# A change to a kernel

A Trainium2 kernel in raw Bass. Each change is traced through the code before it is run; then its result is given, and at the end why.

## The inputs

From the reference program:

~~~python
kernel_name = 'mk_lm_tower_d2_tok_ids256_r4_230e69'
~~~

The reference program's inputs, by name, type and shape:

~~~text
x: int32 [2, 1024]
L0_tok_W: float32 [50257, 64]
L0_attn_Wq: float32 [64, 64]
L0_attn_Wkv: float32 [128, 64]
L0_attn_Wproj: float32 [64, 64]
L0_attn_bproj: float32 [64]
L0_ffn_ln1_w: float32 [64]
L0_ffn_ln2_w: float32 [64]
L0_ffn_wq: float32 [64, 64]
L0_ffn_wk: float32 [32, 64]
L0_ffn_wv: float32 [32, 64]
L0_ffn_wo: float32 [64, 64]
L0_ffn_router_w: float32 [8, 64]
L0_ffn_w1: float32 [8, 170, 64]
L0_ffn_w2: float32 [8, 64, 170]
L0_ffn_w3: float32 [8, 170, 64]
L1_attn_u_w: float32 [192, 64]
L1_attn_u_b: float32 [192]
L1_attn_v_w: float32 [192, 64]
L1_attn_v_b: float32 [192]
L1_attn_o_w: float32 [64, 192]
L1_attn_o_b: float32 [64]
L1_attn_t_w: float32 [64, 64]
L1_attn_t_b: float32 [64]
L1_attn_pos_w: float32 [8, 1]
L1_attn_pos_b: float32 [8]
L1_attn_rpe_lw: float32 [3, 8, 8]
L1_attn_rpe_lb: float32 [3, 8]
L1_attn_out_w: float32 [192, 8]
L1_attn_out_b: float32 [192]
L1_ffn_weight: float32 [64, 64]
L1_ffn_bias: float32 [64]
~~~

## The kernel

This version passes the check below. Parts that the changes do not touch are left out, as marked.

~~~python
from contextlib import ExitStack
import numpy as np
# ... lines 3 to 9 stand in the diff
ACT = mybir.ActivationFunctionType
AXX = mybir.AxisListType.X
P = 128
B, N, C = 2, 1024, 64
NT = N // P
H1 = 8
NH, NKV, HD = 4, 2, 16
NE, HID = 8, 170
NPAIR = NE // 2
# ... lines 19 to 22 left out
L = N // 2
# ... lines 24 to 26 left out
V_TILES = (0, 2, 1, 3, 4, 6, 5, 7)
STREAM_WINDOW = (1, 2, 0)
NU = L // 2 // P
NM = L // P
NK = L // P
CONSTANTS = {n: i + 1 for i, n in enumerate(("geo_zero", "geo_ones", "va1_ones", "va2_zero", "va2_ones", "wst_zero",
                                             "wpc_zero"))}
NORMS = {"var1": 1, "var2": 2, "msq2": 3, "var2b_hi": 4, "var2b_lo": 5, "var3": 6, "var3b": 7, "var4": 8,
         "std1": 1, "std2": 2, "rms2": 3, "rms2b_hi": 4, "rms2b_lo": 5, "std3": 6, "rms3b": 7, "std4": 8}
EARLY_AF = 5
GR = R + 1
NEG = -1.0e30
NTERM = 6
Q_SLOTS = ((1, 4, 1), (4, 6, 1), (0, 1, 1))
K_SLOTS = ((0, 5, 2), (1, 6, 4), (3, 4, 1))
MROW = HD * NTERM
# ... lines 43 to 50 stand in the diff
SUMMED = ALL_PAIRS - 2
DUOS = {(n, n3): None for n in range(ALL_PAIRS) for n3 in range(3)}
DUOS[4, 1], DUOS[5, 1] = 0, 1
# ... lines 54 to 56 left out
TOP_UNITS = [(0, 0, (0, 1, 2, 3)), (0, 1, (0, 1)), (0, 1, (2, 3)), (1, 1, (0, 1)), (1, 1, (2, 3)), (1, 0, (0, 1, 2, 3))]
# ... lines 58 to 66 left out
ROW_ITEMS = [row_items(c, heads) for _, c, heads in TOP_UNITS]
COL_UNITS = [(0, 0, 0), (0, 0, 1), (0, 1, 0), (0, 1, 1), (1, 1, 0), (1, 1, 1), (1, 0, 0), (1, 0, 1)]
TOP_OF = [0, 0, 1, 2, 3, 4, 5, 5]
COL_STEPS = [(k, j) for k, (_, c, _) in enumerate(COL_UNITS) for j in range(4 * c + 4)]
# ... lines 71 to 84 left out
RING_BANKS = (0, 1, 6)
RING_BESIDE = (2, 2, 2, 2, 2, 3, 0, 3, 1, 3, 2, 2, 3, 1, 3, 1, 2, 2, 3, 1, 3, 3, 2, 1,
               0, 2, 1, 3, 0, 3, 1, 1, 2, 0, 0, 2, 2, 1, 0, 0, 1, 1, 3, 3, 1, 0, 0, 12)
# ... lines 88 to 97 stand in the diff
ORDER = list(RING[:COLS_FROM])
_todo = list(RING[COLS_FROM:])
# ... lines 100 to 111 left out
RING_ORDER = [x for x in ORDER if x[0] not in ("cols", "pv", "norm")]
RING_LAST = {bank: max(n for n in range(len(RING_ORDER)) if RING_BANKS[n % 3] == bank) + 1 for bank in RING_BANKS}
WCOLS = {}
_at = 0
for _n, _w in (("q1", P), ("kv1", 2 * P), ("proj1", P), ("q2", P), ("q2r", P), ("k2", 64), ("k2r", 64), ("v2", 64),
               ("wo2", P), ("v3", 2 * D1), ("u3", 2 * D1), ("o3", 3 * P), ("t3", P), ("w4", P),
               ("bproj", P), ("ub", 2 * D1), ("vb", 2 * D1), ("ob", P), ("tb", P), ("b4", P), ("ln2", P),
               ("ln1", 1), ("mask_c", P), ("mask_k", 16), ("eidx", P), ("enum", P)):
# ... lines 120 to 122 left out
RCOLS = {}
_at = 0
for _n, _w in (("lag", 2 * P), ("ones", P), ("l0", P), ("l1", P), ("l2", P), ("pw", 1), ("pb", 1), ("b0", 1), ("b1", 1),
               ("b2", 1), ("outw", NW * D1), ("alt", NM * 2)):
    RCOLS[_n] = (_at, _at + _w)
    _at += _w
# ... lines 129 to 139 stand in the diff
    shape[dim] = n
    return v.broadcast_to(shape)
def build(nc, idx, emb, pe, wpack, rpack, epack, ident, bfc, rope, tm, tu, tk, out):
    with ExitStack() as ctx:
        def sb(name, shape, dt=F32):
            return ctx.enter_context(nc.sbuf_tensor(name, shape, dt))
        def sem(name):
            return ctx.enter_context(nc.semaphore(name))
        ps = ctx.enter_context(nc.psum_tensor("ps", [P, 8, 512], F32))
# ... lines 149 to 152 left out
        idt = sb("idt", [P, P])
        bfc_s = sb("bfc_s", [P, 4 * P + B * NPAIR * P], BF16)
        arena = sb("arena", [P, 2 * NT * N])
# ... lines 156 to 158 left out
        xc = sb("xc", [P, NT, B, C])
        sq = sb("sq", [P, NT, B, C])
        x1 = sb("x1", [P, NT, B, C])
        xT = sb("xT", [P, N])
        st = sb("st", [P, 12, NT * B])
        rw = sb("rw", [P, 8, NT * B * NE])
        def W(name, lo=0, hi=None):
            a, b = WCOLS[name]
            return w[:, a + lo:(b if hi is None else a + hi)]
        def RP(name):
            a, b = RCOLS[name]
            return rp[:, a:b]
# ... lines 171 to 179 stand in the diff
            a = 3 * P + (b * NPAIR + pr) * P
            return bfc_s[:, a:a + P]
        def plan(region, *parts):
            at, views = 0, []
            for shape, dt in parts:
                cols = int(np.prod(shape)) // (2 if dt == BF16 else 1)
                v = region[:, at:at + cols]
                at += cols
                v = v if dt == F32 else v.bitcast(dt)
                names = ["a", "b", "c", "d"][:len(shape)]
                if len(shape) > 1:
                    v = v.rearrange("p (%s) -> p %s" % (" ".join(names), " ".join(names)),
                                    **dict(zip(names[1:], shape[1:])))
                views.append(v)
# ... lines 194 to 207 stand in the diff
        gt2 = sb("gt2", [P, P])
        af = sb("af", [P, NK, 2, NW, D1])
        afx = sb("afx", [P, 2, NW, D1])
        cbd = sb("cbd", [P, 144])
# ... lines 212 to 214 left out
        mrow = sb("mrow", [48, 2, P], BF16)
        mpc = sb("mpc", [P, 2, 48], BF16)
        wpc = sb("wpc", [P, NT, 3, 32], BF16)
        unused = sb("unused", [1, 16])
# ... lines 219 to 228 stand in the diff
        kr, krest = kr_[:, 0:512], kr_[:, 512:N]
# ... lines 230 to 236 stand in the diff
        def S(name):
            if name not in names:
                names[name] = sem(name)
            return names[name]
        def mm(o, l, r, start=True, stop=True, **kw):
            return nc.tensor.matmul(o, l, r, start=start, stop=stop, **kw)
        block = ctx.enter_context(nc.Block())
        @block.sync
        def _(sp):
            sp.dma_start(idx_s[:], idx).then_inc(ld_idx, 16)
            sp.dma_start(rp[:], rpack).then_inc(ld_rp, 16)
            sp.dma_start(idt[:], ident).then_inc(ld_id, 16)
            sp.dma_start(pe_s[:], pe).then_inc(ld_pe, 16)
            sp.dma_start(w[:], wpack).then_inc(ld_w, 16)
            sp.dma_start(rope_s[:], rope).then_inc(ld_rope, 16)
            for c in range(2):
                sp.dma_start(rope_k[64 * c:64 * c + 64], rope[0:64, :, c * 512:(c + 1) * 512]).then_inc(ld_rope, 16)
            sp.dma_start(bfc_s[:], bfc).then_inc(ld_bf, 16)
            at = 3 * P + B * NPAIR * P
            for b in range(B):
                sp.dma_start(kst[MROW:KROWS, b * NKV:b * NKV + NKV].rearrange("p g t -> p (g t)").rearrange("p (n t) -> p n t", t=P),
                             spread(bfc[0:65:32, at:at + P], 1, NKV * N // P)).then_inc(ld_ones, 16)
            for a, (lo, hi) in enumerate(SLICES):
                sp.wait_ge(gathered[a], 16 * B * (hi - lo))
# ... lines 261 to 271 stand in the diff
                             pieces_q[c][at:at + 16].rearrange("p n t -> p (n t)")).then_inc(S("stacks%d" % done), 16)
            def stack_k(b, c, g, done):
                at = 64 * c + 16 * (b * NKV + g)
                sp.dma_start(kst[0:MROW, b * NKV + g, c * 512:(c + 1) * 512],
                             pieces_k[at:at + 16].rearrange("p n t -> p (n t)")).then_inc(S("stacks%d" % done), 16)
            sp.wait_ge(S("q_pieces"), 1)
            sp.wait_ge(S("copies"), 1)
            stack_q(0, 0, 0, 0)
            stack_q(0, 0, 1, 0)
            sp.wait_ge(S("k_pieces"), 1)
# ... lines 282 to 299 left out
            for m, (b, c, heads) in enumerate(TOP_UNITS):
# ... lines 301 to 303 left out
                lo, n = b * NH + heads[0], len(heads)
# ... lines 305 to 311 left out
        def _(pool):
            def step(ins):
                chain[0] += 1
                ins.then_inc(pool_chain, 1)
                pool.wait_ge(pool_chain, chain[0])
# ... lines 317 to 326 left out
            nc.gpsimd.memset(geo[:], 0.0).then_inc(S("constants"), 1)
            pool.wait_ge(S("constants"), CONSTANTS["geo_zero"])
            nc.gpsimd.memset(geo[:, 0, :, R:R + 1], 2.0).then_inc(S("constants"), 1)
            nc.gpsimd.memset(va1[:, :, P:P + 1], 1.0).then_inc(S("constants"), 1)
            pool.wait_ge(S("qmin"), 1)
            nc.gpsimd.memset(va2[:], 0.0).then_inc(S("constants"), 1)
            pool.wait_ge(S("constants"), CONSTANTS["va2_zero"])
            nc.gpsimd.memset(va2[:, :, :, :, HD:HD + 1], 1.0).then_inc(S("constants"), 1)
            for a, (lo, hi) in enumerate(SLICES):
                pool.wait_ge(gathered[a], 16 * B * (hi - lo))
            pool.wait_ge(S("constants"), CONSTANTS["va2_ones"])
            def duplicate(n):
# ... lines 339 to 363 stand in the diff
                nc.gpsimd.memset(wpc[:], 0.0).then_inc(S("constants"), 1)
                pool.wait_ge(ld_w, 16)
                bias = W("ub", 0, 4 * D1).rearrange("p (x b c) -> p x b c", x=2, b=B)[0:96, :, 0]
                left = xc[0:96].rearrange("p j b c -> p (j b c)")[:, 0:2 * D1].rearrange("p (x c) -> p x c", x=2)
                pool.wait_ge(S("constants"), CONSTANTS["wpc_zero"])
# ... lines 369 to 375 left out
            def top_pieces(m):
                _, c, heads = TOP_UNITS[m]
# ... lines 378 to 389 left out
            def diagonal(n):
# ... lines 391 to 394 left out
                lo = step_from(n)
# ... lines 396 to 406 left out
                    diagonal(x)
            pool.wait_ge(S("powers"), 1)
# ... lines 409 to 414 stand in the diff
                for pr in range(NPAIR):
                    n = t * NPAIR + pr
# ... lines 417 to 420 left out
                    if pr == 0:
                        nc.gpsimd.tensor_copy(z, zp_[:, n % 2, :]).then_inc(S("zsum"), 1)
# ... lines 423 to 436 left out
                nc.gpsimd.tensor_tensor(dst[:, 0], p1[:, 0], p1[:, 1], ALU.subtract).then_inc(S("part"), 1)
                nc.gpsimd.tensor_tensor(dst[:, 1], p2[:, 0], p2[:, 1], ALU.add).then_inc(S("part"), 1)
# ... lines 439 to 442 left out
        def _(pe):
# ... lines 444 to 458 left out
            def keep_warm(n, bank):
                for _ in range(n):
                    mm(ps[:, bank], ident_b, bfc_s[:, 0:512])
# ... lines 462 to 529 left out
            for x, name in enumerate(("k2", "k2r")):
                for c in range(2):
                    ins = mm(ps[64 * c:64 * c + 64, 6 + x], W(name), xT[:, c * 512:(c + 1) * 512],
                             tile_position=(0, 64 * c), skip_group_check=True)
# ... lines 534 to 561 left out
            def score_rows(m, n):
                b, c, _ = TOP_UNITS[m]
                i, heads, key0, wd, part = ROW_ITEMS[m][n]
                for group in STACKS_OF.get((m, n), ()):
                    pe.wait_ge(S("stacks%d" % group), STACKED[group])
                bank = ring_bank()
# ... lines 568 to 574 left out
            def top_transpose(m):
                n = 12 * len(TOP_UNITS[m][2])
                pe.wait_ge(S("top_pieces"), m + 1)
                bank = ring_bank()
                mm(ps[0:n, bank, 0:P], mpc[:, m % 2, 0:n], ident_b).then_inc(S("ring"), 1)
            def score_cols(n):
# ... lines 581 to 588 left out
                lo, bank = step_from(n), 2 + 2 * (n % 2)
# ... lines 590 to 593 left out
            def weighted(pair):
                k, _ = COL_STEPS[2 * pair]
# ... lines 596 to 603 left out
                for x in range(2):
                    n = 2 * pair + x
                    j = COL_STEPS[n][1]
                    lo = 0 if j == 1 else step_from(n)
                    for y in range(2):
                        g = 2 * x + y
                        ins = mm(ps[32 * g:32 * g + 32, 7, lo:512], va2[:, j, b, hp, :], pt[:, n % PT_SLOTS, y, lo:512],
                                 start=(j < 2), stop=(j >= 4 * c + 2), tile_position=(0, 32 * g))
                ins.then_inc(S("pv"), 1)
# ... lines 613 to 619 stand in the diff
                    for hp in range(2):
                        ins = mm(ps[:, bank, j * P + hp * 64:j * P + hp * 64 + 64], yT[:, (k + hp) % 4, j * P:(j + 1) * P], E("ii"))
                ins.then_inc(S("ring"), 1)
            def token_transposes(c):
                for b in range(B):
                    pe.wait_ge(S("ring_read"), RING_ORDER.index(("y", b, c)) + 1)
                bank = ring_bank()
# ... lines 627 to 646 stand in the diff
                bank = ring_bank()
                for j in range(4):
                    ins = mm(ps[:, bank, j * P:(j + 1) * P], xT[:, (4 * c + j) * P:(4 * c + j + 1) * P], W("wo2"))
                ins.then_inc(S("ring"), 1)
            for at, (kind, x, y) in enumerate(ORDER):
# ... lines 652 to 662 left out
                    y_transposes(x, y)
                elif kind == "yT":
# ... lines 665 to 676 stand in the diff
                b, hf = TILES[t]
                n = u_at[0]
                u_at[0] += 1
                if n < 2:
# ... lines 681 to 694 stand in the diff
                b, hf = TILES[t]
                if n == 0:
                    pe.wait_ge(S("wst"), 1)
# ... lines 698 to 706 stand in the diff
                pr = order[n][1]
                if n >= 2:
                    pe.wait_ge(S("zpair"), n - 1)
                pe.wait_ge(S("gated"), 3 * n + 2)
# ... lines 711 to 714 left out
            def down_rest(n):
                pr = order[n][1]
                for k in range(2):
                    r = k ^ (n % 2)
                    ins = mm(ps[64 * k:64 * k + 64, 5 + n % 2], E("w2r", pr * P + 64 * k, pr * P + 64 * k + 64)[64 * r:64 * r + 64],
                             gh[64 * r:64 * r + 64, n % GSLOTS, 2, :], start=False, stop=True,
                             tile_position=(64 * r, 64 * k), skip_group_check=True)
# ... lines 722 to 730 left out
            def weight_transposes(a, bank):
                pe.wait_ge(S("wpc"), 3 if a == 1 else 6)
                for j in range(4 * a, 4 * a + 4):
                    ins = mm(ps[0:96, bank, (j % 4) * P:(j % 4 + 1) * P], wpc[:, j].rearrange("p q e -> p (q e)"), ident_b)
                ins.then_inc(S("wT"), 1)
            def experts_out(t):
                b, hf = TILES[t]
# ... lines 738 to 744 left out
            def last_experts_out():
                for x in range(3):
# ... lines 747 to 750 left out
                    for j in range(4):
                        z = zp_[:, (SUMMED + x - 1) % 2, j * P:(j + 1) * P] if x else zacc[1][:, j * P:(j + 1) * P]
                        ins = mm(ps[:, 0, j * P + 64:j * P + 128], z, E("ii"), start=(x == 0 and j == 0), stop=x == 2,
                                 skip_group_check=True)
                ins.then_inc(S("moe"), 1)
            order = [(t, pr) for t in range(4) for pr in range(NPAIR)]
            for n, (t, pr) in enumerate(order):
                for n3 in range(3):
                    up(t, pr, n3)
# ... lines 760 to 778 stand in the diff
            transposes(x1, 2, S("n3"), S("T3"))
            def uv(n):
                tile = V_TILES[n] if n < NT else n - NT
                at = (tile // 4) * L + (1 - tile // 2 % 2) * (L // 2) + tile % 2 * P
                bank = 4 + 2 * (n % 2) if n < NT else 6
# ... lines 784 to 860 left out
        def _(act):
            chain = [0]
            def step(ins):
                chain[0] += 1
                ins.then_inc(act_chain, 1)
                act.wait_ge(act_chain, chain[0])
# ... lines 867 to 877 left out
            def next_function(func):
                nc.scalar.activation(unused[:, loads[0]:loads[0] + 1], idt[0:1, 0:1], func)
                loads[0] += 1
            act.wait_ge(ld_id, 16)
            next_function(ACT.Sqrt)
            def first_squares(a):
                lo, hi = SLICES[a]
# ... lines 885 to 942 left out
            def piece(n, value, pcs, slots, part, src):
# ... lines 944 to 966 left out
            nc.scalar.copy(afx[:, 0], af[:, 0, 0]).then_inc(S("af_done"), 1)
            def y_copy(k):
                act.wait_ge(S("pv"), UNIT_END[k] // 2)
                if k >= 4:
                    b, c, _ = COL_UNITS[k - 4]
                    act.wait_ge(S("ring"), RING_ORDER.index(("y", b, c)) + 1)
                nc.scalar.copy(yT[:, k % 4], ps[:, 7]).then_inc(S("yT"), 1)
            act.wait_ge(S("ring_read"), RING_ORDER.index(("top", 0, 0)) + 1)
            act.dma_start(qst[MROW:KROWS, 0, 0:NH], mrow[0:12 * NH, 0]).then_inc(S("top_rows0"), 16)
            for n, (k, j) in enumerate(COL_STEPS):
# ... lines 977 to 984 stand in the diff
                nc.scalar.activation(pt[:, n % PT_SLOTS, :, lo:512], ps[:, bank:bank + 2, lo:512], ACT.Exp,
                                     scale=HD ** -0.5).then_inc(S("exp_done"), 1)
                if n - 4 in UNIT_END[:-1]:
                    y_copy(UNIT_END.index(n - 4))
# ... lines 989 to 998 stand in the diff
            def router_exp(a):
                act.wait_ge(S("lmax"), 2 - a)
                half = slice(64 * a, 64 * a + 64)
                nc.scalar.activation(rw[:, 1, half], rw[:, 0, half], ACT.Exp).then_inc(S("lexp"), 1)
            second_squares(1)
# ... lines 1004 to 1010 stand in the diff
            for n in range(ALL_PAIRS):
                for n3 in range(3):
                    m = 3 * n + n3
                    act.wait_ge(S("up"), m + 1)
# ... lines 1015 to 1027 stand in the diff
                        for d in (2 * DUOS[n, n3], 2 * DUOS[n, n3] + 1):
                            act.wait_ge(S("wbp"), d + 1)
# ... lines 1030 to 1035 stand in the diff
                    nc.scalar.copy(wst[0:96, 512:N], ps[0:96, 6]).then_inc(S("wst"), 1)
            next_function(ACT.Sqrt)
            squares(3, xc, (1, 0))
            act.wait_ge(S("mean_squares"), NORMS["var3"])
            nc.scalar.activation(st[:, 3], st[:, 2], ACT.Sqrt).then_inc(S("roots"), 1)
            next_function(ACT.Silu)
            act.wait_ge(S("T3"), 1)
            nc.scalar.copy(xT[:, 0:L // 2], ps[:, 2, 0:L // 2][:, ::-1]).then_inc(S("xT3_lo"), 1)
            nc.scalar.copy(xT[:, L // 2:L], ps[:, 2, L // 2:L]).then_inc(S("xT3_lo"), 1)
# ... lines 1045 to 1048 left out
            for n in range(2 * NT):
                act.wait_ge(S("uv"), n + 1)
                bank = 4 + 2 * (n % 2) if n < NT else 6
# ... lines 1052 to 1080 left out
        def _(dve):
            V = nc.vector
            chain = [0]
            def step(ins):
                chain[0] += 1
                ins.then_inc(dve_chain, 1)
                dve.wait_ge(dve_chain, chain[0])
# ... lines 1088 to 1099 left out
            def half3(t, a):
                return t[:, 4 * a:4 * a + 4].rearrange("p j b c -> p (j b) c")
            def half2(t, a):
                return t[:, 4 * a:4 * a + 4].rearrange("p j b c -> p (j b c)")
            def halfj(t, a):
                return t[:, 4 * a:4 * a + 4].rearrange("p j b c -> p j (b c)")
            def hst(k, a):
                return st[:, k, 8 * a:8 * a + 8]
# ... lines 1108 to 1147 left out
            def embed(a):
                lo, hi = SLICES[a]
# ... lines 1150 to 1156 left out
            def first_sums(a):
                lo, hi = SLICES[a]
# ... lines 1159 to 1233 left out
            dve.wait_ge(S("roots"), NORMS["std2"])
            step(V.reciprocal(st[:, 4], st[:, 3]))
            step(V.tensor_tensor(st[:, 5], st[:, 4], st[:, 4], ALU.mult))
            step(V.tensor_tensor(st[:, 5], st[:, 5], st[:, 1], ALU.mult))
            V.tensor_scalar(st[:, 5], st[:, 5], 1.0 / C, 1e-6, ALU.mult, ALU.add).then_inc(S("mean_squares"), 1)
            step(V.tensor_tensor(flat3(x1), flat3(xc), per_token(st[:, 4]), ALU.mult))
# ... lines 1240 to 1252 stand in the diff
                V.tensor_tensor(dst, ps[:, banks], tables[0], ALU.mult).then_inc(S("rope_read"), 1)
                dve.wait_ge(S("qk2"), 2 * n + 2)
                V.tensor_tensor(rest, ps[:, banks + 1], tables[1], ALU.mult).then_inc(S("rope_read"), 1)
                dve.wait_ge(S("rope_read"), 2 * n + 2)
                V.tensor_tensor(dst, dst, rest, ALU.add).then_inc(S("rotated"), 1)
            def rest_of(value, x, pcs, slots, rest):
                dve.wait_ge(S("rounded"), value)
                V.tensor_tensor(rest, x, pcs[:, slots[0][0]], ALU.subtract).then_inc(S("rest"), 1)
            def last_piece(value, pcs, slots, rest, done):
                dve.wait_ge(S("rounded"), value)
                V.tensor_tensor(pcs[:, slots[2][0]], rest, pcs[:, slots[1][0]], ALU.subtract).then_inc(done, 1)
            turn(0, 4, qr[:, 0:512], tmp[:, 0:512], [rope_s[:, x, 0:512] for x in range(2)])
            turn(1, 6, kr, krest, [rope_k[:, x] for x in range(2)])
            rest_of(1, qr[:, 0:512], pieces_q0, Q_SLOTS, tmp[:, 0:512])
            rest_of(2, kr, pieces_k, K_SLOTS, krest)
# ... lines 1268 to 1274 stand in the diff
            def reduce_rows(n, m, item):
                i, heads, _, wd, part = ROW_ITEMS[m][item]
                at = heads[0] - TOP_UNITS[m][2][0]
                src = ps[:, RING_BANKS[n % 3], 0:len(heads) * wd].rearrange("p (h t) -> p h t", t=wd)
                V.tensor_reduce(top_view(m, part)[:, at:at + len(heads), i], src, AXX, ALU.max, negate=True).then_inc(S("ring_read"), 1)
            def divide(n, b, c):
                y = ps[:, RING_BANKS[n % 3]].rearrange("p (j h d) -> p j h d", j=4, h=NH)
                at = 16 * (2 * b + c)
# ... lines 1283 to 1285 left out
                V.tensor_tensor(sq[:, 4 * c:4 * c + 4, b, :].rearrange("p j (h d) -> p j h d", d=HD), y[:, :, :, 0:HD],
                                spread(dn, 3, HD), ALU.mult).then_inc(S("ring_read"), 1)
            def norm_sums(a):
# ... lines 1289 to 1306 stand in the diff
                    last_piece(6, pieces_q1, Q_SLOTS, tmp[:, 512:N], S("q_pieces"))
                dve.wait_ge(S("ring"), n + 1)
                if kind == "rows":
                    reduce_rows(n, x, y)
                    if y == len(ROW_ITEMS[x]) - 1 and TOP_UNITS[x][1] == 1:
                        cols = 4 * len(TOP_UNITS[x][2])
                        dve.wait_ge(S("ring_read"), n + 1)
                        V.tensor_tensor(rw[:, x, 16:16 + cols], rw[:, x, 0:cols], rw[:, x, 16:16 + cols],
                                        ALU.min).then_inc(S("top_all"), 1)
                elif kind == "top":
# ... lines 1317 to 1319 left out
                    V.tensor_copy(mrow[0:rows, x % 2], ps[0:rows, bank, 0:P]).then_inc(S("ring_read"), 1)
                elif kind == "y":
                    divide(n, x, y)
                elif kind == "yT":
# ... lines 1324 to 1335 stand in the diff
            each = lambda v: spread(v, 2, NE)
            def logit_rests(a):
                g = slice(8 * a, 8 * a + 8)
                dve.wait_ge(S("logits"), 2 - a)
                step(V.tensor_reduce(st[:, 5, g], lg[:, g], AXX, ALU.max))
                V.tensor_tensor(g3(0)[:, g], lg[:, g], each(st[:, 5, g]), ALU.subtract).then_inc(S("lmax"), 1)
            gates = [0]
            def gate():
                m = gates[0]
                gates[0] += 1
                n, n3 = m // 3, m % 3
# ... lines 1347 to 1349 left out
                V.tensor_tensor(gh[:, n % GSLOTS, n3], ps[:, 2 + m % 3], sil[:, m % 2], ALU.mult).then_inc(S("gated"), 1)
            def to_gate(m):
                while gates[0] <= m:
                    n, n3 = gates[0] // 3, gates[0] % 3
                    gate()
                    if DUOS[n, n3] is not None:
                        weigh(2 * DUOS[n, n3])
                        weigh(2 * DUOS[n, n3] + 1)
            def next_gate():
                to_gate(gates[0])
            def choose(a, beside):
# ... lines 1361 to 1392 left out
                step(V.tensor_tensor(r16, w16, pieces_w[0], ALU.subtract))
                V.tensor_copy(pieces_w[1], r16).then_inc(S("wpc"), 1)
                beside()
# ... lines 1396 to 1410 stand in the diff
            centre(3, S("mean_squares"), add_bank(h, 0, S("moe"), (1, 0)), (1, 0))
            dve.wait_ge(S("roots"), NORMS["std3"])
            step(V.reciprocal(st[:, 4], st[:, 3]))
# ... lines 1414 to 1416 left out
            V.tensor_copy(xT[:, L + L // 2:N], ps[:, 3, L // 2:L]).then_inc(S("xT3_hi"), 1)
# ... lines 1418 to 1448 left out
            for unit in range(NB * NU):
# ... lines 1450 to 1456 left out
                at = 4 * (unit // NU) + unit % NU
# ... lines 1458 to 1516 left out
def kernel(**inputs):
# ... lines 1518 to 1531 left out
    def put(name, m):
        lo, hi = WCOLS[name]
# ... lines 1534 to 1565 left out
    def rput(name, m):
        lo, hi = RCOLS[name]
# ... lines 1568 to 1585 left out
        ow[:, d * GR:d * GR + R, d] = a["L1_attn_out_w"].T
        ow[:, d * GR + R, d] = a["L1_attn_out_b"]
# ... lines 1588 to 1602 stand in the diff
    ep[:, ECOLS["w2m"][0]:ECOLS["w2m"][1]] = w2[:, :, :P].transpose(2, 0, 1).reshape(P, -1)
    t = np.zeros((P, NPAIR, 2, C), f32)
    for pr in range(NPAIR):
# ... lines 1606 to 1632 left out
~~~

## The check

Each version is built for the chip and then run in the instruction-level simulator with its race detector on. The run must end, and the outputs must be finite and agree with the reference within bounds. A version can fail by a data race, a semaphore race, a deadlock, NaN or inf, wrong values, a read of memory that it has not written, or a refusal by the build. The simulator fills memory that was never written with NaN and refuses most reads of bytes that still belong to an earlier tile.

## Change 1, to the kernel above

~~~diff
--- before.py
+++ after.py
@@ -3,7 +3,6 @@
 import concourse.bass as bass
 from concourse import mybir
 F32 = mybir.dt.float32
-F32R = mybir.dt.float32r
 BF16 = mybir.dt.bfloat16
 I32 = mybir.dt.int32
 ALU = mybir.AluOpType
@@ -43,8 +42,6 @@
 KROWS = MROW + 3
 TOPK_OFF = float(NE)
 SLICES = ((0, 4), (4, 6), (6, 8))
-E_PART = 1027
-LOW_CUTS = (1048, 1560, 2584)
 LAG = 4
 GSLOTS = LAG + 1
 ALL_PAIRS = 4 * NPAIR
@@ -88,10 +85,11 @@
 PV_BEHIND = (2, 3, 5, 5, 5, 7, 6, 6, 5, 6, 7, 4, 5, 6, 6, 5, 5, 5, 5, 4, 5, 4, 4, 5)
 Y_BESIDE = {36: [("y", 0, 0)], 45: [("y", 0, 1), ("y", 1, 1)], 47: [("yT", 1, 0)]}
 TILES = ((0, 1), (1, 1), (0, 0), (1, 0))
-LOW_NORM_TILE = 10
-LOW_LOGITS_DUO = 0
-LOW_EXP_TILE = 16
-LOW_ROUTE_DUO = 4
+WARM_NORM = 10
+LOW_NORM_TILE = 14
+LOW_LOGITS_TILE = 17
+LOW_EXP_DUO = 2
+LOW_ROUTE_TILE = 29
 STACKED = (48, 48, 64, 32, 64, 64, 64)
 STACKS_OF = {(0, 0): (0,), (0, 6): (1,), (1, 0): (2,), (2, 0): (3,), (3, 0): (5, 6), (5, 0): (4,)}
 SLOT_STACKS = {0: (0, 1, 4), 1: (2, 5), 3: (3, 6)}
@@ -129,11 +127,12 @@
 RTOT = _at
 ECOLS = {}
 _at = 0
-for _n, _w in (("w1", 12 * P), ("w3", 12 * P), ("rt", 8), ("w2m", NE * 64), ("w2r", NPAIR * P), ("ii", 64)):
+for _n, _w in (("w13", 12 * P), ("rt", 8), ("w2m", NE * 64), ("w2r", NPAIR * P), ("ii", 64)):
     ECOLS[_n] = (_at, _at + _w)
     _at += _w
 ETOT = _at
 NSPLIT = ECOLS["rt"][1]
+SHARE = 8208
 def spread(v, dim, n):
     v = v.unsqueeze(dim)
     shape = list(v.shape)
@@ -171,9 +170,9 @@
         def E(name, lo=0, hi=None):
             a, b = ECOLS[name]
             return ew[:, a - NSPLIT + lo:(b if hi is None else a + hi) - NSPLIT]
-        def EP(piece, name, lo, hi):
+        def EX(half, name, lo, hi):
             a = ECOLS[name][0]
-            return piece[:, a + lo:a + hi]
+            return ex[64 * half:64 * half + 64, a + lo:a + hi]
         mask_ts, mask_st, ident_b = bfc_s[:, 0:P], bfc_s[:, P:2 * P], bfc_s[:, 2 * P:3 * P]
         one_rows = bfc_s[0:96, 3 * P + B * NPAIR * P:4 * P + B * NPAIR * P]
         def selw(b, pr):
@@ -194,14 +193,13 @@
             assert at <= region.shape[1], (at, region.shape)
             return views
         qst, kst, yT, pt = plan(arena, ([2, B * NH, 512], BF16), ([B * NKV, N], BF16), ([4, 512], F32), ([PT_SLOTS, 2, 512], F32))
-        _, _, _, pieces_q0, pieces_k, pieces_q1, e_raw = plan(
+        _, _, _, pieces_q0, pieces_k, pieces_q1 = plan(
             arena, ([B * NH, N], BF16), ([B * NKV, N], BF16), ([4, 512], F32),
-            ([NTERM, 512], BF16), ([NTERM, 512], BF16), ([NTERM, 512], BF16), ([NSPLIT], F32))
+            ([NTERM, 512], BF16), ([NTERM, 512], BF16), ([NTERM, 512], BF16))
         pieces_q = (pieces_q0, pieces_q1)
         _, _, rope_s, tm_s = plan(arena, ([B * NH, N], BF16), ([B * NKV, N], BF16), ([2, N], F32), ([2, NM, L], F32))
-        fhl, sil, gh, wb, zp_ = plan(arena, ([NT, B, P], F32), ([2, 512], F32), ([GSLOTS, 3, 512], F32),
+        _, sil, gh, wb, zp_ = plan(arena, ([NT, B, P], F32), ([2, 512], F32), ([GSLOTS, 3, 512], F32),
                                      ([2, 512], F32), ([2, 512], F32))
-        fhl = fhl.rearrange("p j b (q c) -> p j b q c", q=2)
         zacc = (xc[:].rearrange("p j b c -> p (j b c)"), sq[:].rearrange("p j b c -> p (j b c)"))
         us, vs, osp, prd = plan(arena, ([NT, 384], F32), ([NT, 384], F32), ([NB * NK, 2, 384], F32), ([4, 2, 384], F32))
         _, yT3 = plan(arena, ([NT, 384], F32), ([NT, 3, P], F32))
@@ -219,10 +217,8 @@
         powers = sb("powers", [P, 8])
         wst = sb("wst", [P, N], BF16)
         uvb = sb("uvb", [96, 2, D1], BF16)
-        with ExitStack() as experts:
-            e_hi, e_lo, xs = (experts.enter_context(nc.sbuf_tensor(n, sh, F32R)) for n, sh in (
-                ("e_hi", [P, NSPLIT]), ("e_lo", [P, NSPLIT]), ("xs", [P, B, N])))
-        share = sb("share", [P, 2 * NSPLIT + B * N])
+        share = sb("share", [P, SHARE])
+        ex, _, xs = plan(share, ([NSPLIT], F32), ([SHARE - NSPLIT - B * N], F32), ([B, N], F32))
         pe_s, va1, kf1, qf1, qr, kr_, gt, rh, geo = plan(
             share, ([NT, C], F32), ([NT, 132], F32), ([NT, B, C], F32), ([N], F32), ([N], F32), ([N], F32),
             ([2, L], F32), ([4, 2 * P], F32), ([2, NM, 32], F32))
@@ -230,7 +226,7 @@
         veo, vsum, y3, ssum = plan(share, ([2, NB, NU, 384], F32), ([2, NU, 384], F32), ([2, 384], F32), ([2, 2, 384], F32))
         ld_idx, ld_pe, ld_rp, ld_id, ld_w, ld_bf, ld_rope, ld_m, ld_e, ld_u, ld_k = (
             sem(n) for n in ("ld_idx", "ld_pe", "ld_rp", "ld_id", "ld_w", "ld_bf", "ld_rope", "ld_m", "ld_e", "ld_u", "ld_k"))
-        ld_ones = sem("ld_ones")
+        ld_ones, ld_x = sem("ld_ones"), sem("ld_x")
         gathered = [sem("gathered_%d" % a) for a in range(len(SLICES))]
         dve_chain, act_chain, pool_chain = sem("dve_chain"), sem("act_chain"), sem("pool_chain")
         names = {}
@@ -261,11 +257,12 @@
             for s in range(2):
                 sp.dma_start(tm_s[:, s], tm[s]).then_inc(ld_m, 16)
             sp.dma_start(ew[:], epack[:, NSPLIT:ETOT]).then_inc(ld_e, 16)
-            sp.dma_start(e_raw, epack[:, 0:NSPLIT]).then_inc(ld_e, 16)
             for s in range(2):
                 sp.dma_start(tu_s[:, s], tu[s]).then_inc(ld_u, 16)
             for s in range(2):
                 sp.dma_start(tk_s[:, s], tk[s]).then_inc(ld_k, 16)
+            sp.wait_ge(S("ctx1"), 1)
+            sp.dma_start(ex, epack[:, 0:NSPLIT]).then_inc(ld_x, 16)
             def stack_q(b, c, hh, done):
                 at = 16 * (b * NH + hh)
                 sp.dma_start(qst[0:MROW, c, b * NH + hh],
@@ -339,25 +336,8 @@
                 pcs, (first, end, by), value = ((pieces_q0, Q_SLOTS[0], 1), (pieces_k, K_SLOTS[0], 2), (pieces_q1, Q_SLOTS[0], 5))[n]
                 pool.wait_ge(S("rounded"), value)
                 nc.gpsimd.tensor_copy(pcs[:, first + by:end:by], spread(pcs[:, first], 1, 2)).then_inc(S("copies"), 1)
-            def split_low(lo, hi):
-                nc.gpsimd.tensor_tensor(e_lo[:, lo:hi], e_raw[:, lo:hi], e_hi[:, lo:hi].bitcast(F32), ALU.subtract).then_inc(S("e_low"), 1)
-            duplicate(0)
-            duplicate(1)
-            pool.wait_ge(S("q_pieces"), 1)
-            pool.wait_ge(S("k_pieces"), 1)
-            pool.wait_ge(S("copies"), 2)
-            pool.wait_ge(S("e_high"), 2)
-            split_low(0, LOW_CUTS[0])
-            duplicate(2)
-            pool.wait_ge(S("e_high"), 3)
-            pool.wait_ge(S("e_low"), 1)
-            split_low(LOW_CUTS[1], LOW_CUTS[2])
-            pool.wait_ge(S("q_pieces"), 2)
-            pool.wait_ge(S("e_low"), 2)
-            split_low(LOW_CUTS[0], LOW_CUTS[1])
-            pool.wait_ge(S("e_low"), 3)
-            pool.wait_ge(S("af_done"), 2 * NK + 2)
-            split_low(LOW_CUTS[2], NSPLIT)
+            for n in range(3):
+                duplicate(n)
             def late_constants():
                 nc.gpsimd.memset(wst[:], 0.0).then_inc(S("constants"), 1)
                 pool.wait_ge(S("constants"), CONSTANTS["wst_zero"])
@@ -409,6 +389,10 @@
             pool.wait_ge(S("mean_squares"), NORMS["var2b_lo"])
             nc.gpsimd.tensor_tensor(st[:, 4, 0:8], st[:, 2, 0:8], powers[:], ALU.pow).then_inc(S("roots"), 1)
             pool.wait_ge(S("roots"), NORMS["rms2b_lo"])
+            low = lambda t: t[:, 0:4].rearrange("p j b c -> p (j b) c")
+            step(nc.gpsimd.tensor_tensor(low(xc), low(x1), spread(st[:, 4, 0:8], 2, C), ALU.mult))
+            nc.gpsimd.tensor_tensor(xc[:, 0:4].rearrange("p j b c -> p j (b c)"), xc[:, 0:4].rearrange("p j b c -> p j (b c)"),
+                                    spread(W("ln2"), 1, 4), ALU.mult).then_inc(S("low_normed"), 1)
             nc.gpsimd.tensor_tensor(h[:], h[:], x1[:], ALU.add).then_inc(S("residual"), 1)
             pool.wait_ge(S("residual"), 1)
             for t, (b, hf) in enumerate(TILES):
@@ -613,7 +597,7 @@
             def y_transposes(b, c):
                 k = COL_UNITS.index((b, c, 0))
                 if k == 0:
-                    pe.wait_ge(ld_e, 32)
+                    pe.wait_ge(ld_e, 16)
                 pe.wait_ge(S("yT"), k + 2)
                 bank = ring_bank()
                 for j in range(4):
@@ -627,20 +611,19 @@
                 for j in range(4):
                     ins = nc.tensor.transpose(ps[:, bank, j * P:(j + 1) * P], sq[:, 4 * c + j].rearrange("p b c -> p (b c)"), idt[:])
                 ins.then_inc(S("ring"), 1)
-            def norm_transposes(a, banks):
-                pe.wait_ge(S("fhl"), 2 if a == 1 else 4)
-                for b in range(B):
-                    for j in range(4 * a, 4 * a + 4):
-                        ins = nc.tensor.transpose(ps[:, banks[b], (j % 4) * P:(j % 4 + 1) * P],
-                                                  fhl[:, j, b].rearrange("p q c -> p (q c)"), idt[:])
-                    ins.then_inc(S("Te"), 1)
+            def norm_transposes(a, b, bank):
+                pe.wait_ge(S(("low_normed", "high_normed")[a]), 1)
+                for j in range(4 * a, 4 * a + 4):
+                    for m in range(2):
+                        ins = mm(ps[64 * m:64 * m + 64, bank, (j % 4) * P:(j % 4 + 1) * P], xc[:, j, b], idt[:],
+                                 tile_position=(0, 64 * m), skip_group_check=True)
+                ins.then_inc(S("Te"), 1)
             def logits(a):
                 pe.wait_ge(S("xs"), 2 if a == 1 else 4)
                 for b in range(B):
                     for j in range(4 * a, 4 * a + 4):
-                        o = ps[:, 7, (j * B + b) * 8:(j * B + b + 1) * 8]
-                        mm(o, xs[:, b, j * P:(j + 1) * P], EP(e_hi, "rt", 0, 8), start=True, stop=False)
-                        ins = mm(o, xs[:, b, j * P:(j + 1) * P], EP(e_lo, "rt", 0, 8), start=False, stop=True)
+                        ins = mm(ps[:, 7, (j * B + b) * 8:(j * B + b + 1) * 8], xs[0:64, b, j * P:(j + 1) * P], EX(0, "rt", 0, 8),
+                                 tile_position=(0, 0))
                 ins.then_inc(S("logits"), 1)
             def out_projection(c):
                 pe.wait_ge(S("ring_read"), RING_ORDER.index(("yT", c, 0)) + 1)
@@ -665,12 +648,13 @@
                     token_transposes(x)
                 elif kind == "norm":
                     pe.wait_ge(S("exp_done"), len(COL_STEPS))
-                    norm_transposes(x, (2, 3))
+                    keep_warm(WARM_NORM, 4)
+                    for b in range(B):
+                        norm_transposes(x, b, 2 + b)
                 else:
                     out_projection(x)
             pe.wait_ge(S("yT"), len(COL_UNITS))
-            pe.wait_ge(S("e_low"), 4)
-            logits(1)
+            pe.wait_ge(ld_x, 16)
             u_at = [0]
             z_at = [0]
             def up(t, pr, n3):
@@ -681,14 +665,13 @@
                     pe.wait_ge(S("ring_read"), RING_LAST[n])
                 if n >= 2:
                     pe.wait_ge(S("silu"), n - 1)
-                rhs = xs[:, b, hf * 512:(hf + 1) * 512]
+                pe.wait_ge(S("xs"), n // 12 + 1)
+                if n >= 3:
+                    pe.wait_ge(S("gated"), n - 2)
                 tile = 3 * pr + n3
-                for m, name in enumerate(("w1", "w3")):
-                    if m == 1 and n >= 3:
-                        pe.wait_ge(S("gated"), n - 2)
-                    o = ps[:, (n % 2, 2 + n % 3)[m]]
-                    mm(o, EP(e_hi, name, tile * P, (tile + 1) * P), rhs, start=True, stop=False)
-                    ins = mm(o, EP(e_lo, name, tile * P, (tile + 1) * P), rhs, start=False, stop=True)
+                for m in range(2):
+                    ins = mm(ps[:, (n % 2, 2 + n % 3)[m]], EX(m, "w13", tile * P, (tile + 1) * P),
+                             xs[64 * m:64 * m + 64, b, hf * 512:(hf + 1) * 512], tile_position=(64 * m, 0), skip_group_check=True)
                 ins.then_inc(S("up"), 1)
             def spread_weights(n):
                 t, pr = order[n]
@@ -698,9 +681,11 @@
                     pe.wait_ge(S("lmax"), 1)
                 else:
                     pe.wait_ge(S("wb"), n)
-                if n == 2 * LOW_LOGITS_DUO + 2:
+                if n == 2:
+                    pe.wait_ge(S("xs"), 4)
+                if n == 4:
                     pe.wait_ge(S("lmax"), 2)
-                if n == 2 * LOW_ROUTE_DUO:
+                if n == 8:
                     pe.wait_ge(S("wst"), 2)
                 mm(ps[:, 7], selw(b, pr), wst[:, hf * 512:(hf + 1) * 512]).then_inc(S("wbp"), 1)
             def down_main(n):
@@ -760,19 +745,25 @@
                     if (n, n3) == (ALL_PAIRS - 1, 2):
                         for early in range(3):
                             experts_out(early)
-                    if 3 * n + n3 == LOW_NORM_TILE:
-                        pe.wait_ge(S("ring_read"), RING_LAST[6])
-                        norm_transposes(0, (5, 6))
+                    m = 3 * n + n3
+                    if m == 0:
+                        logits(1)
+                    if m == LOW_NORM_TILE:
+                        pe.wait_ge(S("wb"), 2)
+                        norm_transposes(0, 0, 7)
+                    if m == LOW_NORM_TILE + 1:
+                        pe.wait_ge(S("xs"), 3)
+                        norm_transposes(0, 1, 7)
+                    if m == LOW_LOGITS_TILE:
+                        pe.wait_ge(S("wb"), 4)
+                        logits(0)
+                    if m == LOW_ROUTE_TILE:
+                        pe.wait_ge(S("wb"), 8)
+                        weight_transposes(0, 7)
                     if DUOS[n, n3] is not None:
-                        if DUOS[n, n3] == LOW_ROUTE_DUO:
-                            pe.wait_ge(S("wb"), 2 * LOW_ROUTE_DUO)
-                            weight_transposes(0, 7)
                         down_duo(DUOS[n, n3])
-                        if DUOS[n, n3] == LOW_LOGITS_DUO:
-                            pe.wait_ge(S("wb"), 2 * LOW_LOGITS_DUO + 2)
-                            logits(0)
                 if n == LAG - 1:
-                    pe.wait_ge(S("xs"), 4)
+                    pe.wait_ge(S("ring_read"), RING_LAST[6])
                     weight_transposes(1, 6)
             last_experts_out()
             keep_warm(22, 6)
@@ -977,8 +968,6 @@
                 act.wait_ge(S("cols"), n + 1)
                 for group in SLOT_STACKS.get(n, ()):
                     act.wait_ge(S("stacks%d" % group), STACKED[group])
-                if n == 4:
-                    act.wait_ge(S("e_low"), 4)
                 if n >= PT_SLOTS:
                     act.wait_ge(S("pv"), (n - PT_SLOTS) // 2 + 1)
                 lo, bank = step_from(n), 2 + 2 * (n % 2)
@@ -989,10 +978,9 @@
             y_copy(len(COL_UNITS) - 2)
             y_copy(len(COL_UNITS) - 1)
             next_function(ACT.Sqrt)
-            def norm_copies(a, banks):
-                for b in range(B):
-                    act.wait_ge(S("Te"), B * (1 - a) + b + 1)
-                    nc.scalar.copy(xs[:, b, a * 512:(a + 1) * 512], ps[:, banks[b]]).then_inc(S("xs"), 1)
+            def norm_copy(a, b, bank):
+                act.wait_ge(S("Te"), B * (1 - a) + b + 1)
+                nc.scalar.copy(xs[:, b, a * 512:(a + 1) * 512], ps[:, bank]).then_inc(S("xs"), 1)
             def second_squares(a):
                 act.wait_ge(S("ring_read"), RING_ORDER.index(("o", a, 0)) + 1)
                 nc.scalar.activation(sq[:, 4 * a:4 * a + 4], x1[:, 4 * a:4 * a + 4], ACT.Square).then_inc(S("squared"), 1)
@@ -1004,7 +992,7 @@
             act.wait_ge(S("mean_squares"), NORMS["var2b_hi"])
             nc.scalar.activation(st[:, 3, 8:16], st[:, 2, 8:16], ACT.Sqrt).then_inc(S("roots"), 1)
             next_function(ACT.Exp)
-            norm_copies(1, (2, 3))
+            norm_copy(1, 0, 2)
             second_squares(0)
             router_exp(1)
             next_function(ACT.Silu)
@@ -1015,13 +1003,9 @@
                     if m >= 2:
                         act.wait_ge(S("gated"), m - 1)
                     nc.scalar.activation(sil[:, m % 2], ps[:, m % 2], ACT.Silu).then_inc(S("silu"), 1)
-                    if m == LOW_NORM_TILE + 1:
-                        norm_copies(0, (5, 6))
-                    if m == LOW_EXP_TILE:
-                        next_function(ACT.Exp)
-                        router_exp(0)
-                        next_function(ACT.Silu)
-                    if DUOS[n, n3] == LOW_ROUTE_DUO:
+                    if m in (LOW_NORM_TILE, LOW_NORM_TILE + 1):
+                        norm_copy(0, m - LOW_NORM_TILE, 7)
+                    if m == LOW_ROUTE_TILE:
                         act.wait_ge(S("wT"), 2)
                         nc.scalar.copy(wst[0:96, 0:512], ps[0:96, 7]).then_inc(S("wst"), 1)
                     if DUOS[n, n3] is not None:
@@ -1030,6 +1014,10 @@
                             if d >= 2:
                                 act.wait_ge(S("zpair"), d - 1)
                             nc.scalar.copy(wb[:, d % 2], ps[:, 7]).then_inc(S("wb"), 1)
+                            if d == 2 * LOW_EXP_DUO:
+                                next_function(ACT.Exp)
+                                router_exp(0)
+                                next_function(ACT.Silu)
                 if n == LAG - 1:
                     act.wait_ge(S("wT"), 1)
                     act.wait_ge(S("constants"), CONSTANTS["wst_zero"])
@@ -1240,13 +1228,7 @@
             dve.wait_ge(S("roots"), NORMS["rms2"])
             step(V.reciprocal(st[:, 7], st[:, 6]))
             scale_rows(sq, x1, 7, S("n2"))
-            def split_experts(part):
-                dve.wait_ge(ld_e, 32)
-                at = slice(part * E_PART, min(NSPLIT, (part + 1) * E_PART))
-                V.tensor_copy(e_hi[:, at], e_raw[:, at]).then_inc(S("e_high"), 1)
-            split_experts(0)
             evac(3, S("T2"), 2, S("xT2_hi"), scale=W("ln1"))
-            split_experts(1)
             dve.wait_ge(ld_rope, 48)
             def turn(n, banks, dst, rest, tables):
                 dve.wait_ge(S("qk2"), 2 * n + 1)
@@ -1268,7 +1250,6 @@
             last_piece(3, pieces_q0, Q_SLOTS, tmp[:, 0:512], S("q_pieces"))
             last_piece(4, pieces_k, K_SLOTS, krest, S("k_pieces"))
             turn(2, 0, qr[:, 512:N], tmp[:, 512:N], [rope_s[:, x, 512:N] for x in range(2)])
-            split_experts(2)
             rest_of(5, qr[:, 512:N], pieces_q1, Q_SLOTS, tmp[:, 512:N])
             def top_view(m, part):
                 return rw[:, m, 16 * part:16 * part + 16].rearrange("p (h i) -> p h i", i=4)
@@ -1289,18 +1270,10 @@
                 square_sums(2, (1, 0)[1 - a:2 - a])
                 V.tensor_scalar(hst(2, a), hst(1, a), 1.0 / C, 1e-6, ALU.mult, ALU.add).then_inc(S("mean_squares"), 1)
             def norm_rows(a):
-                if a == 1:
-                    dve.wait_ge(S("roots"), NORMS["rms2b_hi"])
-                    step(V.reciprocal(hst(4, a), hst(3, a)))
-                else:
-                    dve.wait_ge(S("roots"), NORMS["rms2b_lo"])
+                dve.wait_ge(S("roots"), NORMS["rms2b_hi"])
+                step(V.reciprocal(hst(4, a), hst(3, a)))
                 step(V.tensor_tensor(half3(xc, a), half3(x1, a), spread(hst(4, a), 2, C), ALU.mult))
-                step(V.tensor_tensor(halfj(xc, a), halfj(xc, a), spread(W("ln2"), 1, 4), ALU.mult))
-            def norm_split(a):
-                hi, lo = (fhl[:, 4 * a:4 * a + 4, :, q, :].rearrange("p j b c -> p (j b) c") for q in range(2))
-                V.tensor_copy(hi.bitcast(F32R), half3(xc, a)).then_inc(S("fhl"), 1)
-                dve.wait_ge(S("fhl"), 2 * (1 - a) + 1)
-                V.tensor_tensor(lo, half3(xc, a), hi, ALU.subtract).then_inc(S("fhl"), 1)
+                V.tensor_tensor(halfj(xc, a), halfj(xc, a), spread(W("ln2"), 1, 4), ALU.mult).then_inc(S("high_normed"), 1)
             for n, (kind, x, y) in enumerate(RING_ORDER):
                 bank = RING_BANKS[n % 3]
                 if n == 2:
@@ -1324,12 +1297,14 @@
                     V.tensor_copy(xT[:, x * 512:(x + 1) * 512], ps[:, bank]).then_inc(S("ring_read"), 1)
                     if x == 0:
                         norm_rows(1)
-                        norm_split(1)
                 else:
                     V.tensor_tensor(half2(x1, x), half2(x1, x), ps[:, bank], ALU.add).then_inc(S("ring_read"), 1)
                     if x == 1:
                         norm_sums(1)
             norm_sums(0)
+            dve.wait_ge(S("Te"), 2)
+            dve.wait_ge(S("xs"), 1)
+            V.tensor_copy(xs[:, 1, 512:N], ps[:, 3]).then_inc(S("xs"), 1)
             lg = ps[:, 7, 0:P].rearrange("p (g e) -> p g e", e=NE)
             eidx, enum = (W(k).rearrange("p (g e) -> p g e", e=NE) for k in ("eidx", "enum"))
             g3 = lambda k: rw[:, k].rearrange("p (g e) -> p g e", e=NE)
@@ -1396,15 +1371,11 @@
                 dve.wait_ge(S("wpc"), first + 2)
                 V.tensor_tensor(pieces_w[2], r16, pieces_w[1], ALU.subtract).then_inc(S("wpc"), 1)
             logit_rests(1)
-            to_gate(1)
             dve.wait_ge(S("constants"), CONSTANTS["wpc_zero"])
             choose(1, next_gate)
-            norm_rows(0)
-            next_gate()
-            norm_split(0)
-            to_gate(13)
+            to_gate(LOW_LOGITS_TILE + 1)
             logit_rests(0)
-            to_gate(LOW_EXP_TILE + 2)
+            to_gate(3 * 2 * LOW_EXP_DUO + 8)
             choose(0, next_gate)
             to_gate(3 * ALL_PAIRS - 1)
             dve.wait_ge(S("residual"), 1)
@@ -1588,15 +1559,14 @@
     rput("outw", ow.reshape(P, NW * D1))
     rput("alt", alt)
     ep = np.zeros((P, ETOT), f32)
-    for name, key in (("w1", "L0_ffn_w1"), ("w3", "L0_ffn_w3")):
+    for half, key in enumerate(("L0_ffn_w1", "L0_ffn_w3")):
         src = a[key]
         t = np.zeros((12, P, C), f32)
         for pr in range(NPAIR):
             for k in range(2):
                 t[3 * pr + k] = src[2 * pr + k, :P]
                 t[3 * pr + 2, 64 * (k ^ pr % 2):64 * (k ^ pr % 2) + REM] = src[2 * pr + k, P:]
-        t = t.transpose(2, 0, 1).reshape(C, -1)
-        ep[:, ECOLS[name][0]:ECOLS[name][1]] = np.concatenate([t, t])
+        ep[64 * half:64 * half + 64, ECOLS["w13"][0]:ECOLS["w13"][1]] = t.transpose(2, 0, 1).reshape(C, -1)
     r = a["L0_ffn_router_w"].T
     ep[:, ECOLS["rt"][0]:ECOLS["rt"][1]] = np.concatenate([r, r])
     w2 = a["L0_ffn_w2"]
~~~

### Trace

1. Diff in order.
- F32R, E_PART and LOW_CUTS go; LOW_* tile numbers change; WARM_NORM is added.
- ECOLS: "w13" (1536) replaces w1/w3; NSPLIT falls from 3080 to 1544; SHARE = 8208.
- EX reads 64-partition halves of `ex`.
- `e_raw` and `fhl` leave the arena; `ex` and `xs` become views of `share`; ld_x is new.
- SP: the e_raw DMA goes; wait ctx1, then DMA into `ex`.
- Pool: split_low and its waits go; Pool now normalises the low half of xc (low_normed).
- PE: transposes read xc; logits and up use K=64 fp32; bank 7 takes the low-half transposes.
- ACT: norm_copy per batch; router_exp(0) follows wb 5; the e_low wait goes.
- DVE: split_experts, norm_split and low norm_rows go; it copies bank 3 into xs.
- Host packing of w13.

2. Space. Old share was 2*3080+2048 = 8208 columns, the same as SHARE. `ex` = 0..1544, `xs` = 6160..8208. In the layer-1 plan: pe_s 0..512, va1 512..1568, kf1 to 2592, qf1 to 3616, qr to 4640, kr_ to 5664, gt to 6688, rh to 7712, geo to 7968. So `ex` covers pe_s and most of va1 but not kf1; `xs` covers the tail of gt, rh and geo. No growth.

3. May `ex` land while va1 or pe_s is read? `sp.wait_ge(S("ctx1"), 1)` precedes it. The ctx1 increment is in left-out lines; the name suits the context product that consumes va1, and pe_s feeds everything before it. The printed lines contradict neither. SP stalls here, but every load that layer 1 visibly needs is issued earlier, and the stack DMAs come later. PE reads `ex` only after `pe.wait_ge(ld_x, 16)`. The Trainium skill's DMA page says the full 16 means all data landed, and ld_x has one DMA.

4. Removed af_done wait. It protected e_lo's tail over gt (3080+2584 = 5664). Does `xs` lose that order? ACT's first xs write waits `S("Te")` ≥ 1, which PE raises after `high_normed`. The tensor engine page says matmuls complete in program order, so earlier PE reads of gt, rh and geo are finished; DVE's earlier work precedes high_normed. DVE's own xs write waits Te 2 and xs 1. Ordered.

5. Removed e_low wait at ACT n=4. Arena: qst to 4096, kst to 6144, yT to 8192, pt slot 4 from 12288; pieces_q1 ends at 12800. That overlap was waited for through stacks 3 and 6 at n=3; the rest was e_raw, now absent. The wait has nothing left to guard.

6. ld_e: one DMA remains, so `pe.wait_ge(ld_e, 16)` replaces 32. Host: t is [12,128,64], transposed to [64,1536], one weight per partition half; EX(1) reads partitions 64..127 with `tile_position=(64, 0)`, EX(0) partitions 0..63. rt sits at 1536..1544. The xs halves are identical copies, since the transpose writes partitions 0 and 64 from the same xc. Values agree.

7. Pool normalisation. st[:,4,0:8] is waited for by roots 5; x1 low precedes var2b_lo; ln2 lies in w, for which late_constants waits ld_w. Shapes [P,8,64] and [P,4,128] match. `step` waits between the two. All operands are SBUF, so the ban on PSUM for GpSimd is kept. Is xc low still read elsewhere? late_constants scratch is earlier on Pool; DVE's x1 = xc product precedes the rotary work.

8. xc is also zacc[0], and PE reads xc low as late as m=15, while duo 0's sums begin after m=13. Does Pool's first copy hit xc low? The z line is left out; `last_experts_out` uses `zacc[1][:, j * P:(j + 1) * P]` for the last tile (1,0), so the offset follows hf. Tile 0 is (0,1): xc high, whose transposes precede the expert loop on PE. xc low belongs to tile 2, pair 8, reached only after duo 4. By that mapping the suspicion closes.

9. xs counts. ACT bank 2 gives 1; DVE waits xs 1, then gives 2; PE's m=0 `logits(1)` waits 2, so ACT's later 3 and 4 (Te 3, 4) cannot be mistaken for it. up waits n//12+1: n=0 needs 1, n=12 needs 2, n=24 needs 3, n=36 needs 4; these match TILES. Bank 2 is rewritten by up 0 after xs 1; bank 3 by up 1 after logits(1) has seen xs 2. Bank 4's warm matmuls follow exp_done, have no reader, and precede up 2 on PE.

10. Bank 7.
- m=0: logits(1); spread 0 waits lmax 1.
- m=13: wb 1, 2.
- m=14: waits wb 2, transposes, Te 3, ACT xs 3.
- m=15: waits xs 3, Te 4, xs 4.
- m=16: spread 2 waits xs 4.
- m=17: waits wb 4, logits(0); spread 4 waits lmax 2.
- m=29: waits wb 8, weight transposes; spread 8 waits wst 2.
Each reuse follows its reader. Te for a=0 is 3 and 4, as norm_copy asks.

11. Row tiles: up's two matmuls target banks n%2 and 2+n%3, never one bank, as the PSUM page's row-tile warning requires. K=64 at row 64 appears already in down_rest, column 64 in k2.

12. Deadlock through DVE order. to_gate(18) weighs duos 0 and 1 (m=13, 16); gate 18 needs up 18, which PE issues after logits(0). Then lmax 2 releases spread 4 and ACT's router_exp(0) after wb 5. That fails only if duo 2 sits at m ≤ 18; its place is left out, but `to_gate(3 * 2 * LOW_EXP_DUO + 8)` names 20. weigh 4 and 5 follow with wb 5 and 6. choose(0) then takes gates from 21; PE reaches up 29 before waiting wpc 6, leaving nine gates. choose(1) starts at gate 0 instead of 2, so weight_transposes(1,6) after m=11 is less constrained than before. The number of beside calls is partly unseen. At ACT m=29 the wT wait comes after silu 29. No cycle appears.

13. Bank 6: `pe.wait_ge(S("ring_read"), RING_LAST[6])` now stands before weight_transposes(1, 6); down into bank 6 comes after spread 0's wst 1. roots: 4 by ACT, 5 by Pool after DVE used 4, 6 after the experts. Each threshold has one possible source.

14. Weighing. No printed fault is found. The riskiest access is PE's late read of xc low at m=14 and 15, beside Pool's accumulation in the same tensor; tile order (hf=1 first) closes it, after `low_normed`. Unseen risks are ctx1's exact producer, duo 2's place and the beside count. The forecast is a pass.

Verdict before the run: it passes the check (chance of passing: 81 in 100).

### Result

The version read memory that it had not written, or went out of bounds.

~~~text
RuntimeError: Attempt to read data for sbuf tensor arena (id: 12) accessed memory that's partially uninitialized
~~~

## Trying a fix

The message names only `arena`; no address or instruction is given. By `plan`, `pt` starts at column 8192 with 1024 columns per slot, and `pieces_q1` ends at 12800. Before the change `e_raw` filled 12800 to 15880. In `COL_STEPS`, n=5 is (1, 1), so with at least six slots it uses slot 5, columns 13312 to 14336. ACT's Exp writes only `lo:512`, likely from 128, while `weighted` sets `lo = 0 if j == 1`. The left-out body of `diagonal` likely clears the prefix by an operation that also reads it. Slot 1 holds old pieces there; slot 5 held `e_raw`. Removing that load left the prefix unwritten. A repair can write it before step 5. Pool can do so ahead of its duplicates, without restoring the load.

~~~diff
--- before.py
+++ after.py
@@ -337,4 +337,5 @@
                 pool.wait_ge(S("rounded"), value)
                 nc.gpsimd.tensor_copy(pcs[:, first + by:end:by], spread(pcs[:, first], 1, 2)).then_inc(S("copies"), 1)
+            step(nc.gpsimd.memset(pt[:, 5 % PT_SLOTS, :, 0:P], 0.0))
             for n in range(3):
                 duplicate(n)
~~~

The memset gives both prefixes of slot 5 defined zeros, and `step` orders it before later Pool work. Columns 13312 to 13440 and 13824 to 13952 were inside the old `e_raw`, so no early user should clash. The copies, stack DMAs and Exp follow it through semaphores. The remaining risks are an unseen slot count, a prefix read in another slot, and a later fault in the expert loop that this read hid. A pass is somewhat more likely than not. Chance of passing: 69 in 100.

The patched version passed the check.

The run confirms that slot 5's first `P` columns, written early on Pool, were the missing bytes, and so that there are at least six slots; it was not made on a chip. It does not show which instruction read them: the role of `diagonal` was a guess at left-out lines. The patch cures the fault. It adds one memset and one Pool wait ahead of the duplicates and gives up no part of the change.

## Why change 1 failed

The rule behind the message: for most reads, bytes that are read must have been written. In the original kernel only the deleted `e_raw` load visibly wrote slot 5's first `P` columns before their first use, so they held finite content by accident.

Slot 1's same columns still hold old pieces in the patched version, and its values are right. So something unseen must mask or overwrite such columns before `weighted` sums them. If it is a mask that reads its input, it would be the first reader of slot 5's prefix; the printed lines do not show it.

On a chip they would hold leftovers; whether NaN bits there would reach the output depends on that unseen masking, and was not run.

The trace in hindsight. Step 5 stopped short: "the rest was e_raw, now absent. The wait has nothing left to guard." That holds for the wait itself, which the patched version does not restore. But the step asked only whether an old reader or writer still overlapped `pt`. It did not ask whether the removed DMA had been the first write of bytes that `pt` later reads.

Comparing the write range of the exp with the read range of `weighted` would have raised the question, because the special case `lo = 0 if j == 1` matters only where `step_from(n)` is above 0. No step visited `weighted` for its read range.

The column figures of step 2 and the nine gates of step 12 recount correctly. Step 14 then found no printed fault and listed as unseen risks only `ctx1`, duo 2's place and the beside count; this read was not among them.

To carry over. When a change deletes a buffer that shares memory with a later one, check that every later read range, including widened special cases, is still fully written by something else; the deleted load may have been its only initialiser.
